# A change to a kernel

A Trainium2 kernel in raw Bass for eight cores. Each change is traced through the code before it is run; then its result is given, and at the end why.

## The inputs

From the reference program:

~~~python
kernel_name = 'mk_seq_postln_d1_jaxref_1024_a810b8'
def setup_inputs(seed: int = 0):
    np.random.seed(seed)
    _w = jnp.asarray
    def _L0_attn_setup():
        import jax, jax.numpy as jnp
        import numpy as np
        D_MODEL = 1024
        NUM_HEADS = 16
        B, S = (1, 4096)
        key = jax.random.key(seed)
        kx, kq, kk, kv, ko = jax.random.split(key, 5)
        std = (1.0 / D_MODEL) ** 0.5
        def trunc(k):
            return std * jax.random.truncated_normal(k, -3.0, 3.0, (D_MODEL, D_MODEL), dtype=jnp.float32)
        return {'x': jax.random.normal(kx, (B, S, D_MODEL), dtype=jnp.float32), 'W_Q': trunc(kq), 'W_K': trunc(kk), 'W_V': trunc(kv), 'W_O': trunc(ko)}
    _L0_attn_in = _L0_attn_setup()
    def _L0_ffn_setup():
        import jax, jax.numpy as jnp
        import numpy as np
        DIM = 1024
        HID = 2816
        E = 8
        TOP_K = 2
        EPS = 1e-06
        def _rmsnorm(x, w):
            var = jnp.mean(jnp.square(x), axis=-1, keepdims=True)
            return x * jax.lax.rsqrt(var + EPS) * w
        key = jax.random.key(seed)
        ks = jax.random.split(key, 5)
        x = jax.random.normal(ks[0], (4, 2048, DIM), dtype=jnp.float32)
        norm_weight = jnp.ones((DIM,), dtype=jnp.float32)
        router_weight = jax.random.normal(ks[1], (E, DIM), dtype=jnp.float32) * 0.02
        gate_up_weight = jax.random.normal(ks[2], (E, 2 * HID, DIM), dtype=jnp.float32) * (0.02 / np.sqrt(E))
        down_weight = jax.random.normal(ks[3], (E, DIM, HID), dtype=jnp.float32) * (0.02 / np.sqrt(E))
        residual_alpha = jnp.float32(1.0)
        return {'x': x, 'norm_weight': norm_weight, 'router_weight': router_weight, 'gate_up_weight': gate_up_weight, 'down_weight': down_weight, 'residual_alpha': residual_alpha}
    _L0_ffn_in = _L0_ffn_setup()
    _d = {
        "L0_attn_x": _L0_attn_in["x"],
        "L0_attn_W_Q": _L0_attn_in["W_Q"],
        "L0_attn_W_K": _L0_attn_in["W_K"],
        "L0_attn_W_V": _L0_attn_in["W_V"],
        "L0_attn_W_O": _L0_attn_in["W_O"],
        "L0_ffn_norm_weight": _L0_ffn_in["norm_weight"],
        "L0_ffn_router_weight": _L0_ffn_in["router_weight"],
        "L0_ffn_gate_up_weight": _L0_ffn_in["gate_up_weight"],
        "L0_ffn_down_weight": _L0_ffn_in["down_weight"],
        "L0_ffn_residual_alpha": _L0_ffn_in["residual_alpha"],
    }
    _x0 = _d["L0_attn_x"]
    _d["L0_attn_x"] = jax.random.normal(jax.random.fold_in(jax.random.key(seed), 1), (4, 4096, 1024), dtype=_x0.dtype)
    del _x0
    return _d
~~~

## The kernel

This version passes the check below. Parts that the changes do not touch are left out, as marked.

~~~python
import numpy as np
import concourse.bass as bass
import concourse.mybir as mybir
from concourse.bass_utils import run_bass_kernel_spmd
F32 = mybir.dt.float32
BF16 = mybir.dt.bfloat16
I32 = mybir.dt.int32
AF = mybir.ActivationFunctionType
ALU = mybir.AluOpType
AX = mybir.AxisListType
D = 1024
S = 4096
B = 4
HID = 2816
E = 8
TOK = 2048
HC = HID // 128
NT = TOK // 128
def steps_of(s):
    full = [[(c, 0, 512, 0)] for c in range(8 * s + 1)] + [[(8 * s + 4, 0, 512, 0)]]
    return full + [[(8 * s + 1, 128, 384, 0)], [(8 * s + 5, 128, 384, 0)],
                   [(8 * s + 2, 256, 256, 0), (8 * s + 6, 256, 256, 256)],
                   [(8 * s + 3, 384, 128, 0), (8 * s + 7, 384, 128, 128)]]
STEPS = [(s, k, p) for s in range(4) for k, p in enumerate(steps_of(s))]
NST = len(STEPS)
S0 = [sum(len(steps_of(x)) for x in range(s)) for s in range(5)]
NPAIR = 8
SHIFT = 36.0
LAST_ROW = {False: ("R", 7), True: ("R", 11)}
UNITS_AT = {
    (0, 4): [("K", 0)],
    (1, 4): [("K", 1)], (1, 6): [("K", 2)], (1, 8): [("K", 3)], (1, 10): [("K", 4)], (1, 12): [("K", 5)],
    (2, 4): [("K", 6)], (2, 5): [("R", 0)], (2, 6): [("K", 7)], (2, 7): [("R", 1)], (2, 8): [("Q", 0)], (2, 9): [("R", 2)],
    (2, 10): [("Q", 1)], (2, 11): [("R", 3)], (2, 12): [("Q", 2)], (2, 13): [("R", 4)], (2, 14): [("Q", 3)], (2, 15): [("R", 5)],
    (2, 16): [("V", 0)], (2, 17): [("R", 6)], (2, 18): [("R", 7)], (2, 19): [("V", 1)], (2, 21): [("V", 2)],
    (3, 4): [("R", 8)], (3, 5): [("V", 3)], (3, 6): [("R", 9)], (3, 8): [("R", 10)], (3, 9): [("V", 4)], (3, 10): [("R", 11)],
    (3, 13): [("V", 5)], (3, 14): [("B", 0)], (3, 17): [("V", 6)], (3, 21): [("V", 7)],
}
LN_STEPS = {1: (7, 9, 11, 13), 2: (8, 12, 16, 20), 3: (8, 12, 16, 20)}
WO_STEPS = {1: (4, 5, 6, 7, 8, 9, 10, 11), 2: (4, 6, 8, 10, 12, 14, 16, 18), 3: (4, 6, 8, 10, 12, 14, 16, 18)}
TR_STEPS = {5: 0, 7: 1, 9: 2, 11: 3, 13: 4, 15: 5, 17: 6, 19: 7}
LG_STEPS = {9: 0, 13: 1, 17: 2, 20: 3}
TAIL = [("W", 0, 24), ("T", 0, 16), ("W", 0, 25), ("T", 0, 17), ("W", 0, 26), ("W", 0, 27), ("L", 0, 8), ("T", 0, 18), ("N", 0, 12),
        ("T", 0, 19), ("W", 0, 28), ("W", 0, 29), ("L", 0, 9), ("T", 0, 20), ("N", 0, 13), ("T", 0, 21), ("W", 0, 30), ("W", 0, 31),
        ("L", 0, 10), ("T", 0, 22), ("N", 0, 14), ("T", 0, 23), ("T", 0, 24), ("L", 0, 11), ("T", 0, 25), ("N", 0, 15)] + [
            ("T", 0, 26), ("L", 0, 12), ("T", 0, 27), ("T", 0, 28), ("L", 0, 13), ("T", 0, 29), ("T", 0, 30), ("L", 0, 14), ("T", 0, 31), ("L", 0, 15)]
def units_at(j, s, k):
    if j < NPAIR - 1:
        return [(u, j + 1, 8 * (j % 2) + i if u == "V" else i) for u, i in UNITS_AT.get((s, k), [])
                if u != "V" or j < NPAIR - 2]
    out = []
    if s > 0 and k in WO_STEPS[s]:
        out.append(("W", 0, 8 * (s - 1) + WO_STEPS[s].index(k)))
    if s > 1 and k in TR_STEPS:
        out.append(("T", 0, 8 * (s - 2) + TR_STEPS[k]))
    if s > 1 and k in LG_STEPS:
        out.append(("L", 0, 4 * (s - 2) + LG_STEPS[k]))
    return out
def first_units():
    out = []
    for hw in range(8):
        out.append(("K", 0, hw))
        if hw % 2 == 0:
            out.append(("Q", 0, hw // 2))
        out += [("V", 0, 2 * hw), ("V", 0, 2 * hw + 1), ("R", 0, hw)]
        if hw % 2 == 0:
            out.append(("R", 0, 8 + hw // 2))
    return out + [("B", 0, 0)]
UNO = {}
UEND = []
for u_ in first_units():
    UNO[u_] = len(UNO)
NFIRST = len(UNO)
for j_ in range(NPAIR):
    for s_, k_, _ in STEPS:
        for u_ in units_at(j_, s_, k_):
            UNO[u_] = len(UNO)
        if k_ == S0[s_ + 1] - S0[s_] - 1:
            UEND.append(len(UNO))
for u_ in TAIL:
    if u_[0] != "N":
        UNO[u_] = len(UNO)
NUNIT = len(UNO)
ROWS = [u for u in UNO if u[0] == "R"]
ROWNO = {u: i for i, u in enumerate(ROWS)}
def token_index(half):
    return np.concatenate([np.arange(128) + 128 * (8 * w + 2 * i + half) for w in range(4) for i in range(4)])
NBIG, NSML = 8, 7
ORDER = [0] + [t for i in range(NSML) for t in (i + 1, NBIG + i)]
TILES = [(512 * t, 512) if t < NBIG else (512 * NBIG + 256 * (t - NBIG), 256) for t in ORDER]
SLOTS = 512 * NBIG + 256 * NSML
ROWS0 = [sum(n // 128 for _, n in TILES[:i]) for i in range(len(TILES) + 1)]
RG = 18
RW = 28
NEV = 3
TURN_AT = [6, 10, 14, 18]
STG = [hc for hc in range(HC) if hc not in (1, 5, 9, 13, 16, 20)]
NSTG = len(STG)
C_IOTA, C_TIE, C_THR, C_HC, C_LOW, C_ID2 = 0, 8, 16, 32, 54, 118
NCST = 120
def build_nc():
    nc = bass.Bass("TRN2", target_bir_lowering=False)
    xw = nc.dram_tensor("xw", [8 * 128, 8 * 512], F32, kind="ExternalInput").ap()
    xo = nc.dram_tensor("xo", [TOK, D], F32, kind="ExternalInput").ap()
    wqk = nc.dram_tensor("wqk", [8 * 128, 2 * D], F32, kind="ExternalInput").ap()
    wv = nc.dram_tensor("wv", [4 * 128, 8 * 256], F32, kind="ExternalInput").ap()
    wo = nc.dram_tensor("wo", [128, 8 * D], F32, kind="ExternalInput").ap()
    am = nc.dram_tensor("am", [128, 256], F32, kind="ExternalInput").ap()
    rtt = nc.dram_tensor("rtt", [128, 8 * E], F32, kind="ExternalInput").ap()
    nwt = nc.dram_tensor("nwt", [128, 8], F32, kind="ExternalInput").ap()
    idn = nc.dram_tensor("idn", [128, 128], F32, kind="ExternalInput").ap()
    blk = nc.dram_tensor("blk", [128, 2], F32, kind="ExternalInput").ap()
    nwb = nc.dram_tensor("nwb", [128, D], F32, kind="ExternalInput").ap()
    alb = nc.dram_tensor("alb", [128, 1], F32, kind="ExternalInput").ap()
    wgu = nc.dram_tensor("wgu", [E * HID, 2 * D], F32, kind="ExternalInput").ap()
    wdn = nc.dram_tensor("wdn", [E * HID, D], F32, kind="ExternalInput").ap()
    cst = nc.dram_tensor("cst", [128, NCST], F32, kind="ExternalInput").ap()
    tri = nc.dram_tensor("tri", [128, 256], F32, kind="ExternalInput").ap()
    xres = nc.dram_tensor("xres", [TOK, D], F32, kind="Internal").ap()
    xs = nc.dram_tensor("xs", [SLOTS, D], BF16, kind="Internal").ap()
    wgub = nc.dram_tensor("wgub", [E * NSTG * 128, 2 * D], BF16, kind="Internal").ap()
    wdnb = nc.dram_tensor("wdnb", [E * NSTG * 128, D], BF16, kind="Internal").ap()
    ys = nc.dram_tensor("ys", [SLOTS, D], F32, kind="Internal").ap()
    out = nc.dram_tensor("out", [TOK, D], F32, kind="ExternalOutput").ap()
    cur = [(nc.sbuf_base + 63) // 64 * 64]
    def place(name, shape, dt):
        off = (cur[0] + 63) // 64 * 64
        cur[0] = off + int(np.prod(shape[1:])) * (2 if dt == BF16 else 4)
        assert cur[0] <= nc.sbuf_top, name
        return nc.alloc_sbuf_tensor_at(name, shape, dt, offset=off).ap()
    def place_at(name, shape, dt, off):
        assert off + int(np.prod(shape[1:])) * (2 if dt == BF16 else 4) <= nc.sbuf_top, name
        return nc.alloc_sbuf_tensor_at(name, shape, dt, offset=off).ap()
# ... lines 134 to 157 left out
    xsb = place("xsb", [128, 8 * 4096], BF16)
    y_sb = place("y_sb", [128, 8 * TOK], BF16)
    oK = (cur[0] + 63) // 64 * 64
    kT, qT, vv = [], [], []
    for i in range(2):
        kT.append(place(f"kT{i}", [128, S], BF16))
        qT.append(place(f"qT{i}", [128, TOK], BF16))
        vv.append(place(f"vv{i}", [128, 32 * 384], BF16))
    pt = [place(f"pt{i}", [128, 1024], BF16) for i in range(3)]
    oW = (cur[0] + 63) // 64 * 64
    wqkb = [place(f"wqkb{i}", [128, 2 * D], BF16) for i in range(2)]
    wvb = [place(f"wvb{i}", [128, 8 * 256], BF16) for i in range(2)]
    sq = [place(f"sq{i}", [128, 512], BF16) for i in range(2)]
    oL = (cur[0] + 63) // 64 * 64
    lnS = place("lnS", [128, 512], F32)
    rden = place("rden", [128, 512], F32)
    endA = cur[0]
    cur[0] = oY
    wob = place("wob", [128, 8 * D], BF16)
# ... lines 177 to 201 left out
    sc = [nc.alloc_psum_tensor(f"sc{i}", [128, 1024], F32).ap() for i in range(2)]
    pa = [nc.alloc_psum_tensor(f"pa{i}", [128, 1024], F32).ap() for i in range(2)]
    pb = [t[:, h * 512:(h + 1) * 512] for t in sc + pa for h in range(2)]
    turned = pb[7].bitcast(BF16)
    def vones(buf, c, hh):
        o = c * 384 + hh // 2 * 192 + hh % 2 * 64
        return vv[buf][:, o:o + 128]
    def sem(name):
        return nc.alloc_semaphore(name=name)
    l_x = [sem(f"l_x{i}") for i in range(8)]
    l_wqk = [sem(f"l_wqk{i}") for i in range(2)]
    l_wv = [sem(f"l_wv{i}") for i in range(2)]
# ... lines 214 to 237 left out
    p_u1 = sem("p_u1")
    p_qk = sem("p_qk")
    p_pv = sem("p_pv")
# ... lines 241 to 248 left out
    a_lnl = sem("a_lnl")
    a_rl = sem("a_rl")
# ... lines 251 to 257 left out
    v_const = sem("v_const")
    v_u1 = sem("v_u1")
    v_msk = sem("v_msk")
    v_dg = sem("v_dg")
    v_bm = sem("v_bm")
    v_bound = sem("v_bound")
    v_y = sem("v_y")
    v_z1 = sem("v_z1")
    v_var = sem("v_var")
    v_xh = sem("v_xh")
# ... lines 268 to 281 left out
    NQK = NPAIR * NST
    ST = [stat[:, i * NT:(i + 1) * NT] for i in range(10)]
    sA, sB, nmean, ssq, lnv, rstd, msq, lnm, r2s = ST[:9]
    def col(a, tt):
        return a[:, tt:tt + 1]
    def masked_no(n):
        j, i = n // NST, n % NST
        s, k, _ = STEPS[i]
        d = max(0, k - 8 * s + 1)
        return 32 * j + 8 * s + (0, 1, 2, 3, 4, 6, 8)[d]
    def unit_bank(slot, u):
        return pb[4 + 2 * ((slot + 1) % 2) + u % 2]
    def tensor_program(e):
        def unit(slot, key):
            kind, j, i = key
            u = UNO[key]
            o = unit_bank(slot, u)
            if u >= 2:
                e.wait_ge(v_u1, u - 1)
            if slot >= 1:
                e.wait_ge(v_y, 2 * slot)
            if kind == "K" or kind == "Q":
                hw = i if kind == "K" else 2 * i
                c0 = D if kind == "K" else 0
                e.wait_ge(l_wqk[j % 2], 16 * (j // 2 + 1))
                e.wait_ge(l_x[hw], 16)
                for dc in range(8):
                    m = e.matmul(o[:, :], wqkb[j % 2][:, c0 + dc * 128:c0 + (dc + 1) * 128],
                                 xsb[:, hw * 4096 + dc * 512:hw * 4096 + (dc + 1) * 512], start=(dc == 0), stop=(dc == 7))
            elif kind == "V":
                g = j // 2 if j == 0 else (j + 1) // 2
                e.wait_ge(l_wv[g % 2], 16 * (g // 2 + 1))
                e.wait_ge(l_x[i // 2], 16)
                for t in range(2):
                    x0 = i // 2 * 4096 + i % 2 * 256 + t * 128
                    for dc in range(8):
                        m = e.matmul(o[:, t * 256:(t + 1) * 256], xsb[:, x0 + dc * 512:x0 + dc * 512 + 128],
                                     wvb[g % 2][:, dc * 256:(dc + 1) * 256], start=(dc == 0), stop=(dc == 7))
            elif kind == "R":
                r = ROWNO[key]
                if r == 0:
                    e.wait_ge(l_blk, 16)
                e.wait_ge(g_sq, r + 1)
                m = e.matmul(o[0:2, :], blkb[:, :], sq[r % 2][:, :], start=True, stop=True)
            elif kind == "B":
                e.wait_ge(v_dg, j + 1)
                m = e.matmul(o[:, 0:2], ones2[:, :], kqm[:, 14:16], start=True, stop=True)
            elif kind == "T":
                tt, half = i // 2, i % 2
                if i == 0:
                    e.wait_ge(l_idn, 16)
                e.wait_ge(v_xh, tt + 1)
                for b in range(4):
                    m = e.transpose(o[:, b * 128:(b + 1) * 128],
                                    xh[tt % 8][:, half * 512 + b * 128:half * 512 + (b + 1) * 128], ident[:, :])
            elif kind == "L":
                e.wait_ge(v_u1, UNO[("T", 0, 2 * i + 1)] + 1)
                for dc in range(8):
                    m = e.matmul(o[:, 0:E], xhT[i % 2][:, dc * 128:(dc + 1) * 128], wrt[:, dc * E:(dc + 1) * E],
                                 start=(dc == 0), stop=(dc == 7))
            else:
                tt, half = i // 2, i % 2
                if i == 0:
                    e.wait_ge(l_wot, 16)
                if i % 8 == 0:
                    e.wait_ge(v_y, 2 * (4 * 7 + tt // 4 + 1))
                for ic in range(8):
                    m = e.matmul(o[:, :], y_sb[:, ic * TOK + tt * 128:ic * TOK + (tt + 1) * 128],
                                 wob[:, ic * D + half * 512:ic * D + half * 512 + 512], start=(ic == 0), stop=(ic == 7))
            m.then_inc(p_u1, 1)
        def scores(n):
            j, i = n // NST, n % NST
            s, k, parts = STEPS[i]
            if n >= 2:
                e.wait_ge(a_exp, n - 1)
            if i == 0:
                e.wait_ge(v_u1, max(UNO[("K", j, 7)], UNO[("Q", j, 3)]) + 1)
            for x, (c, q0, w, c0) in enumerate(parts):
                for hh in range(2):
                    m = e.matmul(sc[n % 2][:, hh * 512 + c0:hh * 512 + c0 + w],
                                 kT[j % 2][hh * 64:(hh + 1) * 64, c * 128:(c + 1) * 128],
                                 qT[j % 2][hh * 64:(hh + 1) * 64, s * 512 + q0:s * 512 + q0 + w], start=True, stop=True)
            m.then_inc(p_qk, 1)
        def values(n):
            j, i = n // NST, n % NST
            s, k, parts = STEPS[i]
            slot = 4 * j + s
            e.wait_ge(a_exp, n + 1)
            if k >= 8 * s:
                e.wait_ge(v_msk, masked_no(n))
            if k == 0:
                e.wait_ge(v_u1, UEND[slot - 1] if slot > 0 else NFIRST)
                if slot >= 2:
                    e.wait_ge(v_y, 2 * (slot - 1))
            last = i + 1 == S0[s + 1]
            for x, (c, q0, w, c0) in enumerate(parts):
                for hh in range(2):
                    m = e.matmul(pa[slot % 2][:, hh * 512 + q0:hh * 512 + 512], vones(j // 2 % 2, c, 2 * (j % 2) + hh),
                                 pt[n % 3][:, hh * 512 + c0:hh * 512 + c0 + w], start=(k == 0 and x == 0),
                                 stop=(last and x == len(parts) - 1))
            m.then_inc(p_pv, 1)
        e.wait_ge(v_const, 1)
        for key in first_units():
            unit(-1, key)
        scores(0)
        for n in range(NQK):
            j, i = n // NST, n % NST
            s, k, _ = STEPS[i]
            if n + 1 < NQK:
                scores(n + 1)
            for key in units_at(j, s, k):
                unit(4 * j + s, key)
            if n > 0:
                values(n - 1)
        values(NQK - 1)
        e.wait_ge(a_exp, NQK)
        for key in TAIL:
            if key[0] != "N":
                unit(32, key)
        e.wait_ge(l_tri, 16)
        e.wait_ge(v_m, 1)
        e.matmul(pb[4][:, 0:128], trib[:, 0:128], mbf[:, :], start=True, stop=True).then_inc(p_rank, 1)
        e.matmul(pb[5][:, 0:128], trib[:, 128:256], mbf[:, :], start=True, stop=True).then_inc(p_rank, 1)
        def turn(r):
            e.wait_ge(l_row[r % 4], 16 * (r // 4 + 1))
            if r > 0:
                e.wait_ge(v_xt, r)
            for dc in range(8):
                m = e.transpose(turned[:, dc * 128:(dc + 1) * 128], xrow[r % 4][:, dc * 128:(dc + 1) * 128], idb[:, :])
            m.then_inc(p_tr, 1)
# ... lines 412 to 449 left out
    def scalar_program(e):
        def bound(j):
            b = bnd[j % 2]
            e.wait_ge(v_bm, j + 1)
            e.activation(b[:, 1:2], b[:, 0:1], AF.Ln, bias=smalls[:, 2:3]).then_inc(a_bl, 1)
            e.wait_ge(a_bl, j + 1)
            e.activation(b[:, 2:3], b[:, 1:2], AF.Exp, scale=0.5).then_inc(a_bd, 1)
        def denominator(slot):
            e.wait_ge(p_pv, slot // 4 * NST + S0[slot % 4 + 1])
            if slot >= 1:
                e.wait_ge(a_rl, slot)
            e.activation(lnS[0:64, :], pa[slot % 2][64:128, 0:512], AF.Ln).then_inc(a_lnl, 1)
            e.activation(lnS[64:128, :], pa[slot % 2][0:64, 512:1024], AF.Ln).then_inc(a_lnl, 1)
            e.wait_ge(a_lnl, 2 * slot + 2)
            if slot >= 1:
                e.wait_ge(v_y, 2 * slot)
            e.activation(rden[:, :], lnS[:, :], AF.Exp, scale=-1.0).then_inc(a_rl, 1)
        def moments(tt):
            e.wait_ge(v_z1, tt + 1)
            if tt >= 1:
                e.wait_ge(a_ssq, tt)
            e.activation(sqd1[:, :], xh[tt % 8][:, :], AF.Square, bias=col(nmean, tt), accum_out=col(ssq, tt)).then_inc(a_ssq, 1)
            e.wait_ge(a_ssq, tt + 1)
            e.activation(col(lnv, tt), col(ssq, tt), AF.Ln, scale=1.0 / D, bias=smalls[:, 0:1]).then_inc(a_lnv, 1)
            e.wait_ge(a_lnv, 2 * tt + 1)
            e.activation(col(rstd, tt), col(lnv, tt), AF.Exp, scale=-0.5).then_inc(a_rstd, 1)
            e.wait_ge(v_var, tt + 1)
            e.activation(col(lnm, tt), col(msq, tt), AF.Ln, scale=1.0 / D, bias=smalls[:, 1:2]).then_inc(a_lnv, 1)
            e.wait_ge(a_lnv, 2 * tt + 2)
            e.activation(col(r2s, tt), col(lnm, tt), AF.Exp, scale=-0.5).then_inc(a_rstd, 1)
        bound(0)
        for n in range(NQK):
            j, i = n // NST, n % NST
            s, k, parts = STEPS[i]
            w = sum(p[2] for p in parts)
            e.wait_ge(p_qk, n + 1)
            if n >= 3:
                e.wait_ge(p_pv, n - 2)
            if i == 0:
                e.wait_ge(v_bound, j + 1)
            e.activation(pt[n % 3].rearrange("p (h q) -> p h q", h=2)[:, :, 0:w],
                         sc[n % 2].rearrange("p (h q) -> p h q", h=2)[:, :, 0:w], AF.Exp, scale=0.125,
                         bias=bnd[j % 2][:, 3:4]).then_inc(a_exp, 1)
            if k == 1 and n > 1:
                denominator(4 * j + s - 1)
            if (s, k) == (3, 17) and j < NPAIR - 1:
                bound(j + 1)
            if j == NPAIR - 1 and s > 0 and k in LN_STEPS[s]:
                moments(4 * (s - 1) + LN_STEPS[s].index(k))
        denominator(4 * NPAIR - 1)
        for tt in range(12, 16):
            moments(tt)
        n = 2 * NT
        e.wait_ge(v_lg, 1)
        e.activation(rw[1][:, :], rw[0][:, :], AF.Exp).then_inc(a_ue, 1)
        for i, (base, nn) in enumerate(TILES):
            for hc in range(HC):
                g = HC * i + hc
# ... lines 508 to 511 left out
        for tt in range(NT):
# ... lines 513 to 521 left out
            e.wait_ge(a_lnv, n)
            e.activation(rs[3][:, tt % 3:tt % 3 + 1], rs[2][:, tt % 3:tt % 3 + 1], AF.Exp, scale=-0.5).then_inc(a_rstd, 1)
            e.wait_ge(v_rstd, tt + 1)
            if tt >= 2:
# ... lines 526 to 528 left out
    def vector_program(e):
        steps = [0]
        def step(op):
            steps[0] += 1
            op.then_inc(v_step, 1)
            e.wait_ge(v_step, steps[0])
        e.memset(ones2[:, :], 1.0)
        e.memset(smalls[:, 0:1], 1e-5)
# ... lines 537 to 542 left out
        e.engine_nop().then_inc(v_const, 1)
        def unit(slot, key):
            kind, j, i = key
            u = UNO[key]
            o = unit_bank(slot, u)
            e.wait_ge(p_u1, u + 1)
            if kind == "K":
                if j >= 2:
                    e.wait_ge(p_qk, (j - 1) * NST)
                e.tensor_copy(kT[j % 2][:, i * 512:(i + 1) * 512], o[:, :]).then_inc(v_u1, 1)
            elif kind == "Q":
                if j >= 2:
                    e.wait_ge(p_qk, (j - 1) * NST)
                e.tensor_copy(qT[j % 2][:, i * 512:(i + 1) * 512], o[:, :]).then_inc(v_u1, 1)
            elif kind == "V":
                g = j // 2 if j == 0 else (j + 1) // 2
                if g >= 2:
                    e.wait_ge(p_pv, 2 * (g - 1) * NST)
                e.tensor_copy(vv[g % 2][:, 2 * i * 384:(2 * i + 2) * 384].rearrange("p (c a w) -> p c a w", c=4, a=3)[:, :, 0:3:2, :],
                              o.rearrange("p (c a w) -> p c a w", c=4, a=2)).then_inc(v_u1, 1)
            elif kind == "R":
                if i == 0 and j > 0:
                    e.wait_ge(p_u1, UNO[("B", j - 1, 0)] + 1)
                e.tensor_reduce(kqm[:, i:i + 1], o[0:2, :], axis=AX.X, op=ALU.max).then_inc(v_u1, 1)
                if (kind, i) == LAST_ROW[j > 0]:
                    e.wait_ge(v_u1, u + 1)
                    step(e.tensor_reduce(kqm[:, 12:13], kqm[:, 0:8], axis=AX.X, op=ALU.max))
                    step(e.tensor_reduce(kqm[:, 13:14], kqm[:, 8:12], axis=AX.X, op=ALU.max))
                    step(e.tensor_tensor(kqm[:, 12:13], kqm[:, 12:13], kqm[:, 13:14], ALU.mult))
                    e.tensor_scalar(kqm[:, 14:16], cs[0:2, C_ID2:C_ID2 + 2], kqm[:, 12:13], None, ALU.mult).then_inc(v_dg, 1)
            elif kind == "B":
                if j >= 2:
                    e.wait_ge(a_exp, (j - 1) * NST)
                e.tensor_reduce(bnd[j % 2][:, 0:1], o[:, 0:2], axis=AX.X, op=ALU.max).then_inc(v_u1, 1)
                e.engine_nop().then_inc(v_bm, 1)
            elif kind == "T":
                tt, half = i // 2, i % 2
                if tt >= 2:
                    e.wait_ge(p_u1, UNO[("L", 0, tt - 2)] + 1)
                e.tensor_copy(xhT[tt % 2][:, half * 512:half * 512 + 512], o[:, :]).then_inc(v_u1, 1)
            elif kind == "L":
                e.wait_ge(a_rstd, 2 * i + 2)
                e.tensor_scalar(lgs[:, i * E:(i + 1) * E], o[:, 0:E], col(r2s, i), None, ALU.mult).then_inc(v_u1, 1)
            else:
                tt, half = i // 2, i % 2
                if half == 0:
                    e.wait_ge(l_xo[tt % 2], 16 * (tt // 2 + 1))
                    if tt >= 8:
                        e.wait_ge(l_xres, 16 * (tt - 7))
                        e.wait_ge(p_u1, UNO[("T", 0, 2 * (tt - 8) + 1)] + 1)
                e.scalar_tensor_tensor(xh[tt % 8][:, half * 512:half * 512 + 512], o[:, :], 1.0,
                                       xot[tt % 2][:, half * 512:half * 512 + 512], ALU.mult, ALU.add,
                                       accum_out=col(sA if half == 0 else sB, tt)).then_inc(v_u1, 1)
                if half == 1:
                    e.wait_ge(v_u1, u + 1)
                    step(e.tensor_scalar(col(nmean, tt), col(sA, tt), col(sB, tt), -1.0 / D, ALU.add, ALU.mult))
                    e.engine_nop().then_inc(v_z1, 1)
        def minus_bound(j):
            e.wait_ge(a_bd, j + 1)
            e.tensor_scalar(bnd[j % 2][:, 3:4], bnd[j % 2][:, 2:3], -0.125, SHIFT, ALU.mult, ALU.add).then_inc(v_bound, 1)
        def weighted(slot):
            j, s = slot // 4, slot % 4
            e.wait_ge(a_rl, slot + 1)
            for hh in range(2):
                e.tensor_tensor(y_sb[hh * 64:(hh + 1) * 64, j * TOK + s * 512:j * TOK + (s + 1) * 512],
                                pa[slot % 2][hh * 64:(hh + 1) * 64, hh * 512:(hh + 1) * 512],
                                rden[hh * 64:(hh + 1) * 64, :], ALU.mult).then_inc(v_y, 1)
        def normed(tt):
            e.wait_ge(a_rstd, 2 * tt + 1)
            e.tensor_scalar(col(msq, tt), col(ssq, tt), col(rstd, tt), col(rstd, tt), ALU.mult, ALU.mult).then_inc(v_var, 1)
            e.tensor_scalar(xh[tt % 8][:, :], xh[tt % 8][:, :], col(nmean, tt), col(rstd, tt), ALU.add, ALU.mult).then_inc(v_xh, 1)
            e.wait_ge(a_rstd, 2 * tt + 2)
            e.wait_ge(v_xh, tt + 1)
            e.scalar_tensor_tensor(ntok[:, tt * D:(tt + 1) * D], xh[tt % 8][:, :], col(r2s, tt), nwsb[:, :],
                                   ALU.mult, ALU.mult).then_inc(v_ntok, 1)
        e.wait_ge(l_cst, 16)
        for key in first_units():
            unit(-1, key)
        minus_bound(0)
        e.wait_ge(l_am, 16)
        for n in range(NQK):
            j, i = n // NST, n % NST
            s, k, parts = STEPS[i]
            slot = 4 * j + s
            for x, (c, q0, w, c0) in enumerate(parts):
                if k >= 8 * s:
                    m0 = 0 if c % 8 < 4 else 128
                    e.wait_ge(a_exp, n + 1)
                    p3 = pt[n % 3].rearrange("p (h q) -> p h q", h=2)[:, :, c0:c0 + 128]
                    e.tensor_tensor(p3, p3, amb[:, m0:m0 + 128].unsqueeze(1).to_broadcast([128, 2, 128]), ALU.mult).then_inc(v_msk, 1)
            for key in units_at(j, s, k):
                unit(slot, key)
            if k == 2 and n > 2:
                weighted(slot - 1)
            if (s, k) == (3, 19) and j < NPAIR - 1:
                minus_bound(j + 1)
            if j == NPAIR - 1 and s == 0 and k == 3:
                e.wait_ge(l_nw, 16)
                e.wait_ge(l_rt, 32)
                for dc in range(8):
                    e.tensor_scalar(wrt[:, dc * E:(dc + 1) * E], wrt[:, dc * E:(dc + 1) * E], nwtb[:, dc:dc + 1], None, ALU.mult)
            if j == NPAIR - 1 and s > 0 and k in LN_STEPS[s]:
                normed(4 * (s - 1) + LN_STEPS[s].index(k))
        weighted(4 * NPAIR - 1)
        for key in TAIL:
            if key[0] == "N":
                normed(key[2])
            else:
                unit(32, key)
        e.wait_ge(v_u1, NUNIT)
        e.wait_ge(l_al, 16)
        step(e.tensor_scalar(alsb[:, :], alsb[:, :], -0.5, 2.0, ALU.max, ALU.min))
        step(e.tensor_scalar_mul(alsb[:, :], alsb[:, :], 0.5))
        def t3(a):
            return a.rearrange("p (t e) -> p t e", e=E)
        def over_e(a):
            return a.unsqueeze(2).to_broadcast([128, NT, E])
        def over_t(a):
            return a.unsqueeze(1).to_broadcast([128, NT, E])
# ... lines 662 to 696 left out
        def s8(i):
            return rs[i][:, 0:E]
        full, rem, key, tmp, give, cf, sm, cum = [s8(i) for i in range(8)]
# ... lines 700 to 740 left out
        slot = rw[7]
# ... lines 742 to 751 left out
        def turned_out(i, tq):
            n = TILES[i][1]
            e.wait_ge(p_tr, ROWS0[i] + tq + 1)
            if i >= 2:
                e.wait_ge(p_u, HC * (i - 1))
            e.tensor_copy(xt[i % 2][:, 0:8 * n].rearrange("p (c t) -> p c t", c=8)[:, :, tq * 128:(tq + 1) * 128],
                          turned.rearrange("p (c t) -> p c t", c=8)).then_inc(v_xt, 1)
# ... lines 759 to 779 left out
        def shift(tt):
            k = tt % 3
            e.wait_ge(a_rstd, 2 * NT + tt + 1)
            e.tensor_tensor(rs[4][:, k:k + 1], rs[0][:, 2 * k:2 * k + 1], rs[3][:, k:k + 1], ALU.mult).then_inc(v_rstd, 1)
        for tt in range(NT):
# ... lines 785 to 798 left out
    def gpsimd_program(e):
        def load_wqk(j):
            e.dma_start(out=wqkb[j % 2][:, :], in_=wqk[j * 128:(j + 1) * 128, :]).then_inc(l_wqk[j % 2], 16)
        def load_wv(g):
            e.dma_start(out=wvb[g % 2][:, :], in_=wv[g * 128:(g + 1) * 128, :]).then_inc(l_wv[g % 2], 16)
        def load_x(hw):
            e.dma_start(out=xsb[:, hw * 4096:(hw + 1) * 4096], in_=xw[hw * 128:(hw + 1) * 128, :]).then_inc(l_x[hw], 16)
        def stage(i):
            ex, k, part = i // (2 * NSTG), i // 2 % NSTG, i % 2
            r0, r1 = (ex * HC + STG[k]) * 128, (ex * NSTG + k) * 128
            if part == 0:
                e.dma_start(out=wgub[r1:r1 + 128, :], in_=wgu[r0:r0 + 128, :]).then_inc(l_stg, 16)
            else:
                e.dma_start(out=wdnb[r1:r1 + 128, :], in_=wdn[r0:r0 + 128, :]).then_inc(l_stg, 16)
# ... lines 813 to 817 left out
        for hw in range(2, 8):
# ... lines 819 to 824 left out
        def square(key):
            _, j, i = key
            r = ROWNO[key]
            src = UNO[("K", j, i)] if i < 8 else UNO[("Q", j, i - 8)]
            e.wait_ge(v_u1, src + 1)
            if r >= 2:
                e.wait_ge(p_u1, UNO[ROWS[r - 2]] + 1)
            t = kT[j % 2][:, i * 512:(i + 1) * 512] if i < 8 else qT[j % 2][:, (i - 8) * 512:(i - 7) * 512]
            e.tensor_tensor(sq[r % 2][:, :], t, t, ALU.mult).then_inc(g_sq, 1)
        for key in ROWS[0:12]:
            square(key)
        staged = 0
        for n in range(NQK):
            j, i = n // NST, n % NST
            s, k, _ = STEPS[i]
            if n == (NPAIR - 1) * NST:
                e.wait_ge(p_u1, UNO[("K", 7, 7)] + 1)
                e.wait_ge(p_u1, UNO[("Q", 7, 3)] + 1)
                e.dma_start(out=wob.rearrange("p (c n) -> p c n", c=8), in_=wo.rearrange("p (c n) -> p c n", c=8)).then_inc(l_wot, 16)
            while staged < min((n + 1) * 2 * E * NSTG // (NQK - 24), 2 * E * NSTG):
                if n > 0:
                    e.wait_ge(p_pv, n)
                stage(staged)
                staged += 1
            for kind, jn, i in units_at(j, s, k):
                if kind == "K" or kind == "Q":
                    square(("R", jn, i if kind == "K" else 8 + i))
                if (kind, i) == ("Q", 3) and jn <= NPAIR - 2:
                    load_wqk(jn + 1)
                    if jn % 2 == 0 and jn + 2 <= 6:
                        e.wait_ge(p_u1, UNO[("V", jn - 2, 15)] + 1)
                        load_wv(jn // 2 + 1)
        e.wait_ge(v_idx, 1)
        e.wait_ge(l_xres, 16 * NT)
        def rows_of(g, table, staged):
            i, hc = g // HC, g % HC
            if hc in STG:
                k = NSTG * ORDER[i] + STG.index(hc)
                return staged, widxs[:, k:k + 1]
            k = HC * ORDER[i] + hc
            return table, widx[:, k:k + 1]
        def load_gu(g):
            if g >= RG:
                e.wait_ge(p_u, g - RG + 1)
            table, rows = rows_of(g, wgu, wgub)
            e.indirect_dma_start(out=gu[g % RG][:, :], out_offset=None, in_=table,
                                 in_offset=bass.IndirectOffsetOnAxis(ap=rows, axis=0)).then_inc(l_gu[g % RG], 16)
        def load_wd(w):
            if w >= RW:
                i = (w - RW) // HC
                e.wait_ge(p_d, 2 * ROWS0[i + 1])
            table, rows = rows_of(w, wdn, wdnb)
            e.indirect_dma_start(out=wd[w % RW][:, :], out_offset=None, in_=table,
                                 in_offset=bass.IndirectOffsetOnAxis(ap=rows, axis=0)).then_inc(l_wd[w % RW], 16)
        e.wait_ge(v_pos, 1)
        e.wait_ge(l_zero, 16)
        for tt in range(NT):
# ... lines 882 to 886 left out
        NG = HC * len(TILES)
# ... lines 888 to 896 left out
        for k in range(NEV):
            e.wait_ge(l_ys[k], 16 * len(range(k, ROWS0[-1], NEV)))
        for tt in range(NT):
            if tt >= 3:
# ... lines 901 to 905 left out
    def sync_program(e):
        e.dma_start(out=cs[:, :], in_=cst[:, :]).then_inc(l_cst, 16)
        e.wait_ge(v_const, 1)
        e.wait_ge(l_x[7], 16)
        e.dma_start(out=xs.rearrange("(p r) (a b) -> p (r a) b", p=128, b=256),
                    in_=zt.unsqueeze(1).to_broadcast([128, SLOTS // 128 * 4, 256])).then_inc(l_zero, 16)
        e.dma_start(out=alsb[:, :], in_=alb[:, :]).then_inc(l_al, 16)
        e.dma_start(out=wrt[:, :], in_=rtt[:, :]).then_inc(l_rt, 16)
        e.dma_start(out=nwtb[:, :], in_=nwt[:, :]).then_inc(l_rt, 16)
        e.wait_ge(p_u1, UNO[("K", 7, 7)] + 1)
        e.wait_ge(p_u1, UNO[("Q", 7, 3)] + 1)
        e.dma_start(out=nwsb[:, :], in_=nwb[:, :]).then_inc(l_nw, 16)
        e.dma_start(out=ident[:, :], in_=idn[:, :]).then_inc(l_idn, 16)
        for i in range(2):
            e.dma_start(out=xot[i][:, :], in_=xo[i * 128:(i + 1) * 128, :]).then_inc(l_xo[i], 16)
        for tt in range(NT):
# ... lines 922 to 926 left out
        def load_rows(i):
            base, n = TILES[i]
            for tq in range(n // 128):
                r = ROWS0[i] + tq
                if r >= 4:
                    e.wait_ge(p_tr, r - 3)
                e.dma_start(out=xrow[r % 4][:, :], in_=xs[base + tq * 128:base + (tq + 1) * 128, :]).then_inc(l_row[r % 4], 16)
# ... lines 934 to 937 left out
        for i, (base, n) in enumerate(TILES):
            if i + 2 < len(TILES):
                load_rows(i + 2)
            for tq in range(n // 128):
                r = ROWS0[i] + tq
                e.wait_ge(v_ev, 2 * (r + 1))
                e.dma_start(out=ys[base + tq * 128:base + (tq + 1) * 128, :], in_=ev[r % NEV][:, :]).then_inc(l_ys[r % NEV], 16)
        e.wait_ge(p_u, HC * len(TILES))
        for tt in range(NT + 2):
            if tt < NT:
# ... lines 948 to 958 left out
        def _(e):
            sync_program(e)
        @block.gpsimd
        def _(e):
            gpsimd_program(e)
        @block.vector
        def _(e):
            vector_program(e)
        @block.scalar
        def _(e):
            scalar_program(e)
        @block.tensor
        def _(e):
            tensor_program(e)
# ... lines 973 to 1018 left out
~~~

## The check

Each version is built for the chip and then run in the instruction-level simulator with its race detector on. The run must end, and the outputs must be finite and agree with the reference within bounds. A version can fail by a data race, a semaphore race, a deadlock, NaN or inf, wrong values, a read of memory that it has not written, or a refusal by the build. The simulator fills memory that was never written with NaN and refuses most reads of bytes that still belong to an earlier tile. The race detector takes semaphore waits and drains, with what follows from them, as order. Queue order serves between TensorE's matmuls and transposes, except in the row-tile case below; on another engine it does not order a compute instruction's write after an earlier compute instruction's read, whatever the distance. It also counts as data races, when nothing orders them, two engines on one PSUM bank and 32-partition quadrant, reads included; two matmuls from different row tiles of one tiling mode into one bank and quadrant; and two Pool instructions in which different Q7 cores both read or both write the same 16 partitions, the cores being counted from each operand's start partition. A wait on an engine's compute instruction covers its earlier compute instructions. Most reads of SBUF or PSUM bytes last written under another tensor's name are refused, padding included.

## Change 1, to the kernel above

~~~diff
--- before.py
+++ after.py
@@ -27,35 +27,41 @@
 NPAIR = 8
 SHIFT = 36.0
 LAST_ROW = {False: ("R", 7), True: ("R", 11)}
-UNITS_AT = {
-    (0, 4): [("K", 0)],
-    (1, 4): [("K", 1)], (1, 6): [("K", 2)], (1, 8): [("K", 3)], (1, 10): [("K", 4)], (1, 12): [("K", 5)],
-    (2, 4): [("K", 6)], (2, 5): [("R", 0)], (2, 6): [("K", 7)], (2, 7): [("R", 1)], (2, 8): [("Q", 0)], (2, 9): [("R", 2)],
-    (2, 10): [("Q", 1)], (2, 11): [("R", 3)], (2, 12): [("Q", 2)], (2, 13): [("R", 4)], (2, 14): [("Q", 3)], (2, 15): [("R", 5)],
-    (2, 16): [("V", 0)], (2, 17): [("R", 6)], (2, 18): [("R", 7)], (2, 19): [("V", 1)], (2, 21): [("V", 2)],
-    (3, 4): [("R", 8)], (3, 5): [("V", 3)], (3, 6): [("R", 9)], (3, 8): [("R", 10)], (3, 9): [("V", 4)], (3, 10): [("R", 11)],
-    (3, 13): [("V", 5)], (3, 14): [("B", 0)], (3, 17): [("V", 6)], (3, 21): [("V", 7)],
-}
-LN_STEPS = {1: (7, 9, 11, 13), 2: (8, 12, 16, 20), 3: (8, 12, 16, 20)}
-WO_STEPS = {1: (4, 5, 6, 7, 8, 9, 10, 11), 2: (4, 6, 8, 10, 12, 14, 16, 18), 3: (4, 6, 8, 10, 12, 14, 16, 18)}
-TR_STEPS = {5: 0, 7: 1, 9: 2, 11: 3, 13: 4, 15: 5, 17: 6, 19: 7}
-LG_STEPS = {9: 0, 13: 1, 17: 2, 20: 3}
-TAIL = [("W", 0, 24), ("T", 0, 16), ("W", 0, 25), ("T", 0, 17), ("W", 0, 26), ("W", 0, 27), ("L", 0, 8), ("T", 0, 18), ("N", 0, 12),
-        ("T", 0, 19), ("W", 0, 28), ("W", 0, 29), ("L", 0, 9), ("T", 0, 20), ("N", 0, 13), ("T", 0, 21), ("W", 0, 30), ("W", 0, 31),
-        ("L", 0, 10), ("T", 0, 22), ("N", 0, 14), ("T", 0, 23), ("T", 0, 24), ("L", 0, 11), ("T", 0, 25), ("N", 0, 15)] + [
-            ("T", 0, 26), ("L", 0, 12), ("T", 0, 27), ("T", 0, 28), ("L", 0, 13), ("T", 0, 29), ("T", 0, 30), ("L", 0, 14), ("T", 0, 31), ("L", 0, 15)]
-def units_at(j, s, k):
-    if j < NPAIR - 1:
-        return [(u, j + 1, 8 * (j % 2) + i if u == "V" else i) for u, i in UNITS_AT.get((s, k), [])
-                if u != "V" or j < NPAIR - 2]
+PAIR_UNITS = ["K0", "K1 K2 R0 K3 R1 K4 R2", "K5 R3 K6 R4 K7 R5 Q0 R6 Q1 R7 Q2 R8 Q3 R9",
+              "V0 R10 V1 R11 V2 V3 V4 B0 V5 V6 V7"]
+LAST_TILES = [[], [0, 1], [2, 3, 4, 5], [6, 7, 8, 9, 10, 11]]
+PARTS = {"K": 4, "Q": 4, "V": 4, "W": 4}
+def tile_units(tt):
+    out = [("W", 0, 2 * tt), ("T", 0, 2 * (tt - 2)), ("W", 0, 2 * tt + 1), ("T", 0, 2 * (tt - 2) + 1), ("L", 0, tt - 3)]
+    return [u for u in out if u[2] >= 0]
+def slot_units(j, s):
+    if j == NPAIR - 1:
+        return [u for tt in LAST_TILES[s] for u in tile_units(tt)]
     out = []
-    if s > 0 and k in WO_STEPS[s]:
-        out.append(("W", 0, 8 * (s - 1) + WO_STEPS[s].index(k)))
-    if s > 1 and k in TR_STEPS:
-        out.append(("T", 0, 8 * (s - 2) + TR_STEPS[k]))
-    if s > 1 and k in LG_STEPS:
-        out.append(("L", 0, 4 * (s - 2) + LG_STEPS[k]))
+    for w in PAIR_UNITS[s].split():
+        if w[0] != "V" or j < NPAIR - 2:
+            out.append((w[0], j + 1, 8 * (j % 2) + int(w[1:]) if w[0] == "V" else int(w[1:])))
     return out
+def plan():
+    at = [[] for _ in range(NPAIR * NST)]
+    for j in range(NPAIR):
+        for s in range(4):
+            parts = [(u, q) for u in slot_units(j, s) for q in range(PARTS.get(u[0], 1))]
+            steps = list(range(3 if j < NPAIR - 1 else 5, S0[s + 1] - S0[s]))
+            for x, p in enumerate(parts):
+                at[j * NST + S0[s] + steps[x * len(steps) // len(parts)]].append(p)
+    return at
+UNITS_AT = plan()
+def ended_at(n):
+    return [u for u, q in UNITS_AT[n] if q == PARTS.get(u[0], 1) - 1]
+LN_AT = {n + 1: u[2] // 2 for n in range(NPAIR * NST) for u in ended_at(n) if u[0] == "W" and u[2] % 2 == 1}
+TAIL = []
+for tt_ in range(12, 16):
+    for u_ in tile_units(tt_):
+        TAIL.append(u_)
+        if u_ == ("W", 0, 2 * tt_) and tt_ > 12:
+            TAIL.append(("N", 0, tt_ - 1))
+TAIL += [("T", 0, 28), ("N", 0, 15), ("T", 0, 29), ("L", 0, 13), ("T", 0, 30), ("T", 0, 31), ("L", 0, 14), ("L", 0, 15)]
 def first_units():
     out = []
     for hw in range(8):
@@ -73,7 +79,7 @@
 NFIRST = len(UNO)
 for j_ in range(NPAIR):
     for s_, k_, _ in STEPS:
-        for u_ in units_at(j_, s_, k_):
+        for u_ in ended_at(j_ * NST + S0[s_] + k_):
             UNO[u_] = len(UNO)
         if k_ == S0[s_ + 1] - S0[s_] - 1:
             UEND.append(len(UNO))
@@ -169,8 +175,8 @@
     wvb = [place(f"wvb{i}", [128, 8 * 256], BF16) for i in range(2)]
     sq = [place(f"sq{i}", [128, 512], BF16) for i in range(2)]
     oL = (cur[0] + 63) // 64 * 64
-    lnS = place("lnS", [128, 512], F32)
-    rden = place("rden", [128, 512], F32)
+    num = place("num", [128, 512], F32)
+    den = place("den", [128, 512], F32)
     endA = cur[0]
     cur[0] = oY
     wob = place("wob", [128, 8 * D], BF16)
@@ -261,6 +267,8 @@
     v_dg = sem("v_dg")
     v_bm = sem("v_bm")
     v_bound = sem("v_bound")
+    v_den = sem("v_den")
+    v_num = sem("v_num")
     v_y = sem("v_y")
     v_z1 = sem("v_z1")
     v_var = sem("v_var")
@@ -293,30 +301,36 @@
         return pb[4 + 2 * ((slot + 1) % 2) + u % 2]
     def tensor_program(e):
         def unit(slot, key):
+            for q in range(PARTS.get(key[0], 1)):
+                unit_part(slot, key, q)
+        def unit_part(slot, key, q):
             kind, j, i = key
             u = UNO[key]
             o = unit_bank(slot, u)
-            if u >= 2:
-                e.wait_ge(v_u1, u - 1)
-            if slot >= 1:
-                e.wait_ge(v_y, 2 * slot)
+            if q == 0:
+                if u >= 2:
+                    e.wait_ge(v_u1, u - 1)
+                if slot >= 1:
+                    e.wait_ge(v_num, 2 * slot)
             if kind == "K" or kind == "Q":
                 hw = i if kind == "K" else 2 * i
                 c0 = D if kind == "K" else 0
-                e.wait_ge(l_wqk[j % 2], 16 * (j // 2 + 1))
-                e.wait_ge(l_x[hw], 16)
-                for dc in range(8):
+                if q == 0:
+                    e.wait_ge(l_wqk[j % 2], 16 * (j // 2 + 1))
+                    e.wait_ge(l_x[hw], 16)
+                for dc in range(2 * q, 2 * q + 2):
                     m = e.matmul(o[:, :], wqkb[j % 2][:, c0 + dc * 128:c0 + (dc + 1) * 128],
                                  xsb[:, hw * 4096 + dc * 512:hw * 4096 + (dc + 1) * 512], start=(dc == 0), stop=(dc == 7))
             elif kind == "V":
                 g = j // 2 if j == 0 else (j + 1) // 2
-                e.wait_ge(l_wv[g % 2], 16 * (g // 2 + 1))
-                e.wait_ge(l_x[i // 2], 16)
-                for t in range(2):
-                    x0 = i // 2 * 4096 + i % 2 * 256 + t * 128
-                    for dc in range(8):
-                        m = e.matmul(o[:, t * 256:(t + 1) * 256], xsb[:, x0 + dc * 512:x0 + dc * 512 + 128],
-                                     wvb[g % 2][:, dc * 256:(dc + 1) * 256], start=(dc == 0), stop=(dc == 7))
+                if q == 0:
+                    e.wait_ge(l_wv[g % 2], 16 * (g // 2 + 1))
+                    e.wait_ge(l_x[i // 2], 16)
+                t = q // 2
+                x0 = i // 2 * 4096 + i % 2 * 256 + t * 128
+                for dc in range(4 * (q % 2), 4 * (q % 2) + 4):
+                    m = e.matmul(o[:, t * 256:(t + 1) * 256], xsb[:, x0 + dc * 512:x0 + dc * 512 + 128],
+                                 wvb[g % 2][:, dc * 256:(dc + 1) * 256], start=(dc == 0), stop=(dc == 7))
             elif kind == "R":
                 r = ROWNO[key]
                 if r == 0:
@@ -341,14 +355,15 @@
                                  start=(dc == 0), stop=(dc == 7))
             else:
                 tt, half = i // 2, i % 2
-                if i == 0:
+                if i == 0 and q == 0:
                     e.wait_ge(l_wot, 16)
-                if i % 8 == 0:
-                    e.wait_ge(v_y, 2 * (4 * 7 + tt // 4 + 1))
-                for ic in range(8):
+                if i % 8 == 0 and q == 0:
+                    e.wait_ge(v_y, 4 * 7 + tt // 4 + 1)
+                for ic in range(2 * q, 2 * q + 2):
                     m = e.matmul(o[:, :], y_sb[:, ic * TOK + tt * 128:ic * TOK + (tt + 1) * 128],
                                  wob[:, ic * D + half * 512:ic * D + half * 512 + 512], start=(ic == 0), stop=(ic == 7))
-            m.then_inc(p_u1, 1)
+            if q == PARTS.get(kind, 1) - 1:
+                m.then_inc(p_u1, 1)
         def scores(n):
             j, i = n // NST, n % NST
             s, k, parts = STEPS[i]
@@ -372,7 +387,7 @@
             if k == 0:
                 e.wait_ge(v_u1, UEND[slot - 1] if slot > 0 else NFIRST)
                 if slot >= 2:
-                    e.wait_ge(v_y, 2 * (slot - 1))
+                    e.wait_ge(v_num, 2 * (slot - 1))
             last = i + 1 == S0[s + 1]
             for x, (c, q0, w, c0) in enumerate(parts):
                 for hh in range(2):
@@ -389,8 +404,8 @@
             s, k, _ = STEPS[i]
             if n + 1 < NQK:
                 scores(n + 1)
-            for key in units_at(j, s, k):
-                unit(4 * j + s, key)
+            for key, q in UNITS_AT[n]:
+                unit_part(4 * j + s, key, q)
             if n > 0:
                 values(n - 1)
         values(NQK - 1)
@@ -455,15 +470,10 @@
             e.wait_ge(a_bl, j + 1)
             e.activation(b[:, 2:3], b[:, 1:2], AF.Exp, scale=0.5).then_inc(a_bd, 1)
         def denominator(slot):
-            e.wait_ge(p_pv, slot // 4 * NST + S0[slot % 4 + 1])
-            if slot >= 1:
-                e.wait_ge(a_rl, slot)
-            e.activation(lnS[0:64, :], pa[slot % 2][64:128, 0:512], AF.Ln).then_inc(a_lnl, 1)
-            e.activation(lnS[64:128, :], pa[slot % 2][0:64, 512:1024], AF.Ln).then_inc(a_lnl, 1)
-            e.wait_ge(a_lnl, 2 * slot + 2)
-            if slot >= 1:
-                e.wait_ge(v_y, 2 * slot)
-            e.activation(rden[:, :], lnS[:, :], AF.Exp, scale=-1.0).then_inc(a_rl, 1)
+            e.wait_ge(v_den, 2 * (slot + 1))
+            e.activation(den[:, :], den[:, :], AF.Ln).then_inc(a_lnl, 1)
+            e.wait_ge(a_lnl, slot + 1)
+            e.activation(den[:, :], den[:, :], AF.Exp, scale=-1.0).then_inc(a_rl, 1)
         def moments(tt):
             e.wait_ge(v_z1, tt + 1)
             if tt >= 1:
@@ -490,12 +500,15 @@
             e.activation(pt[n % 3].rearrange("p (h q) -> p h q", h=2)[:, :, 0:w],
                          sc[n % 2].rearrange("p (h q) -> p h q", h=2)[:, :, 0:w], AF.Exp, scale=0.125,
                          bias=bnd[j % 2][:, 3:4]).then_inc(a_exp, 1)
-            if k == 1 and n > 1:
+            if k == 3 and n > 3:
                 denominator(4 * j + s - 1)
-            if (s, k) == (3, 17) and j < NPAIR - 1:
+            if (s, k) == (3, 22) and j < NPAIR - 1:
                 bound(j + 1)
-            if j == NPAIR - 1 and s > 0 and k in LN_STEPS[s]:
-                moments(4 * (s - 1) + LN_STEPS[s].index(k))
+            if n in LN_AT:
+                moments(LN_AT[n])
+        for tt in range(12):
+            if tt not in [LN_AT[n] for n in LN_AT if n < NQK]:
+                moments(tt)
         denominator(4 * NPAIR - 1)
         for tt in range(12, 16):
             moments(tt)
@@ -600,13 +613,18 @@
         def minus_bound(j):
             e.wait_ge(a_bd, j + 1)
             e.tensor_scalar(bnd[j % 2][:, 3:4], bnd[j % 2][:, 2:3], -0.125, SHIFT, ALU.mult, ALU.add).then_inc(v_bound, 1)
+        def sums_out(slot):
+            e.wait_ge(p_pv, slot // 4 * NST + S0[slot % 4 + 1])
+            e.tensor_copy(den[0:64, :], pa[slot % 2][64:128, 0:512]).then_inc(v_den, 1)
+            e.tensor_copy(den[64:128, :], pa[slot % 2][0:64, 512:1024]).then_inc(v_den, 1)
+        def values_out(slot):
+            e.tensor_copy(num[0:64, :], pa[slot % 2][0:64, 0:512]).then_inc(v_num, 1)
+            e.tensor_copy(num[64:128, :], pa[slot % 2][64:128, 512:1024]).then_inc(v_num, 1)
         def weighted(slot):
             j, s = slot // 4, slot % 4
             e.wait_ge(a_rl, slot + 1)
-            for hh in range(2):
-                e.tensor_tensor(y_sb[hh * 64:(hh + 1) * 64, j * TOK + s * 512:j * TOK + (s + 1) * 512],
-                                pa[slot % 2][hh * 64:(hh + 1) * 64, hh * 512:(hh + 1) * 512],
-                                rden[hh * 64:(hh + 1) * 64, :], ALU.mult).then_inc(v_y, 1)
+            e.wait_ge(v_num, 2 * (slot + 1))
+            e.tensor_tensor(y_sb[:, j * TOK + s * 512:j * TOK + (s + 1) * 512], num[:, :], den[:, :], ALU.mult).then_inc(v_y, 1)
         def normed(tt):
             e.wait_ge(a_rstd, 2 * tt + 1)
             e.tensor_scalar(col(msq, tt), col(ssq, tt), col(rstd, tt), col(rstd, tt), ALU.mult, ALU.mult).then_inc(v_var, 1)
@@ -630,19 +648,28 @@
                     e.wait_ge(a_exp, n + 1)
                     p3 = pt[n % 3].rearrange("p (h q) -> p h q", h=2)[:, :, c0:c0 + 128]
                     e.tensor_tensor(p3, p3, amb[:, m0:m0 + 128].unsqueeze(1).to_broadcast([128, 2, 128]), ALU.mult).then_inc(v_msk, 1)
-            for key in units_at(j, s, k):
+            if k == 1 and n > 1:
+                sums_out(slot - 1)
+            if k == 2 and n > 2:
+                values_out(slot - 1)
+            for key in ended_at(n):
                 unit(slot, key)
-            if k == 2 and n > 2:
+            if k == 4 and n > 4:
                 weighted(slot - 1)
-            if (s, k) == (3, 19) and j < NPAIR - 1:
+            if (s, k) == (3, 24) and j < NPAIR - 1:
                 minus_bound(j + 1)
             if j == NPAIR - 1 and s == 0 and k == 3:
                 e.wait_ge(l_nw, 16)
                 e.wait_ge(l_rt, 32)
                 for dc in range(8):
                     e.tensor_scalar(wrt[:, dc * E:(dc + 1) * E], wrt[:, dc * E:(dc + 1) * E], nwtb[:, dc:dc + 1], None, ALU.mult)
-            if j == NPAIR - 1 and s > 0 and k in LN_STEPS[s]:
-                normed(4 * (s - 1) + LN_STEPS[s].index(k))
+            if n - 1 in LN_AT:
+                normed(LN_AT[n - 1])
+        for tt in range(12):
+            if tt not in [LN_AT[n - 1] for n in range(NQK) if n - 1 in LN_AT]:
+                normed(tt)
+        sums_out(4 * NPAIR - 1)
+        values_out(4 * NPAIR - 1)
         weighted(4 * NPAIR - 1)
         for key in TAIL:
             if key[0] == "N":
@@ -846,7 +873,7 @@
                     e.wait_ge(p_pv, n)
                 stage(staged)
                 staged += 1
-            for kind, jn, i in units_at(j, s, k):
+            for kind, jn, i in ended_at(n):
                 if kind == "K" or kind == "Q":
                     square(("R", jn, i if kind == "K" else 8 + i))
                 if (kind, i) == ("Q", 3) and jn <= NPAIR - 2:
~~~

### Trace

1. The hunks, in order.
- Schedule tables: `PAIR_UNITS`, `LAST_TILES`, `PARTS`, `plan()`, `UNITS_AT[n]`, `ended_at(n)`, `LN_AT` and a new `TAIL` replace the fixed step tables. Unit order (`UNO`), `UEND` and row order change.
- SBUF: `lnS`, `rden` become `num`, `den`, same shapes and F32. New semaphores `v_den`, `v_num`.
- TensorE: `unit_part` cuts K, Q, V, W units into four parts with waits at `q == 0` and `p_u1` at the last part. `v_y` waits become `v_num`; W's `v_y` count becomes `4 * 7 + tt // 4 + 1`.
- ScalarE: `denominator` works in place on `den` at k == 3; `bound` moves to step 22; `moments` runs at `n in LN_AT`, with a catch-up loop.
- VectorE: `sums_out` at k == 1, `values_out` at k == 2, `weighted` at k == 4, `minus_bound` at 24; `normed` runs at `n - 1 in LN_AT`, with a catch-up loop.
- Pool: the square loop walks `ended_at(n)`.

2. Step counts: `steps_of(s)` has 6, 14, 22, 30 entries, so S0 = [0, 6, 20, 42, 72] and NST = 72, NQK = 576. These are used below.

3. `den` and `num`: does `sums_out(slot)` overwrite `den` while `weighted(slot-1)` still reads it? Both are on VectorE, so queue order does not serve. `weighted(slot-1)` sits at k == 4 of the slot. A later mask in the same slot (s = 0: k == 5) increments `v_msk`, and the last `values` waits `v_msk >= masked_no(n)`, which for the last step is 32j + 8s + 8, the final mask. `sums_out` waits the resulting `p_pv`. The chain weighted, mask, values, `sums_out` covers the read, and likewise `num`. ScalarE's Ln waits `v_den` at 2(slot+1), Exp waits `a_lnl` at slot+1, and `weighted` waits `a_rl` and `v_num`, so read-after-write is covered too.

4. PSUM: units of a slot write the `pa` half that the previous slot accumulated in. At `q == 0` they wait `v_num >= 2 * slot`; for slot 1 that is 2, both copies of `values_out(0)`. Those follow `sums_out(0)` on VectorE, and a wait on an engine's compute instruction covers its earlier compute instructions. Accumulating again in that half waits `v_num` at 2(slot-1) and `v_u1` at `UEND[slot-1]`. The copies are F32 and at most one PSUM input each; `weighted` now has two SBUF inputs both starting at partition 0. No conflict arises here.

5. Splitting a unit: could another `start` clear its partial sums? The Trainium skill's PSUM page says a first matmul clears only its own bank over the quadrants written. Parts run in unit order, alternate units alternate banks by `u % 2`, and in-between `scores` and `values` write other banks. In V, the group for t = 0 ends before t = 1 starts. All parts of a unit stay within one slot.

6. Pool: staging waits `p_pv >= n` before that iteration's squares. Could an R unit need a square of its own step? In slot 1 there are 19 parts on 11 steps: K1 ends at index 1, K2 at 4, R0 is at 4, K3 ends at 6, R1 is at 7, K4 ends at 9, R2 at 10. R1 needs K1, R2 needs K2, both earlier. In slot 2, R9 (x = 34, index 18) needs Q1 (x = 23, index 12). Square r waits row r - 2, which always stands ahead in TensorE order or right after its source unit. The two-unit lag prevents a cycle there.

7. Bounds: B0 falls at step 3 + 22*27//35 = 19 normally, and at step 3 + 18 = 21 in pair 6, where V is absent. `bound` at 22 and `minus_bound` at 24 come afterwards. V's `g` and the `load_wv` conditions match the same keys: jn = 4 waits ("V", 2, 15), which pair 1 produces.

8. The `v_y` count: `weighted` now increments once per slot. W0 waits 29, given by `weighted(28)` in slot 29 at k == 4; W starts at step 5. W24 waits 32, given by `weighted(31)` before the tail. The numbers agree.

9. The last pair's layernorm: where do `moments` and `normed` fall? For slot 29 (j = 7, s = 1) `LAST_TILES[1]` is [0, 1]; the T and L entries have negative indices and are filtered, leaving W0, W1, W2, W3, 16 parts over steps 5 to 13 (9 steps). W1's last part is x = 7, 7*9//16 = 3, hence step k = 8, n = 504 + 6 + 8 = 518. So `LN_AT[519] = 0`.
ScalarE calls `moments(0)` at n = 519 (k = 9). VectorE calls `normed(0)` where `n - 1 in LN_AT`, at n = 520 (k = 10).

10. Does `moments(0)` need `normed(0)`? It does: after the rstd Exp it has `e.wait_ge(v_var, tt + 1)`, 1 here, and `v_var` is incremented in `normed` by the `msq` instruction. So ScalarE stops at n = 519, having issued exps 0 to 519: `a_exp` reaches 520 and no more.

11. Can VectorE reach `normed(0)` at n = 520? Its iteration first runs the mask code. For s = 1, `k >= 8 * s` is 10 >= 8, true, with part (9, 128, 384, 0). It executes `e.wait_ge(a_exp, n + 1)`, that is 521. Exp number 520 is issued by ScalarE only at the top of iteration 520, after `moments(0)` returns. ScalarE waits VectorE's `v_var`; VectorE waits ScalarE's `a_exp`. Neither queue can pass its wait.

12. Could an earlier increment open it? `v_z1` for tile 0 comes at VectorE step 518, so `moments(0)` does start and gets as far as the `v_var` wait. No earlier `normed` call exists; the catch-up loops stand after the whole loop. The removed schedule placed both in one step, where the mask needed only the exp that precedes `moments`. The new offset of one removes that. In unmasked steps the offset is harmless: scores for n + 1 and units need only earlier exps.

13. Remaining places: the catch-up does cover tile 11. W23 ends at x = 63, 63*25//66 = 23, step 28, so `moments(11)` is at 575 and `normed(11)` falls after the loop. Tiles end about four steps apart in slots 30 and 31, so no `LN_AT` key collides. The left-out parts of scalar_program and sync_program do not stand between the two waits.

14. Weighing: steps 3 to 8 give no fault before pair 7. The cycle at n = 519 and 520 is independent of timing, since it follows from the program order of two queues. The forecast is a deadlock, found when the simulator stops.

Verdict before the run: it deadlocks (chance of passing: 3 in 100).

### Result

The version deadlocked.

~~~text
DeadlockException: Deadlock detected!
simulate(): machine quiescent with 5 timeline(s) still parked — deadlock:
  Core 0: ACT waits for DVE, DVE waits for ACT.
  Core 0: ACT is stuck at I-8771 (EventSemaphore, just before kernel.py:487): v_var (Sem223) is 0 and must be >= 1. DVE I-4898 (TensorScalarPtr, kernel.py:630) would add 1, but comes 3 instructions after I-4895, where DVE is stuck; 15 more instructions would add to it.
  Core 0: DVE is stuck at I-4895 (EventSemaphore, just before kernel.py:650): a_exp (Sem203) is 520 and must be >= 521. ACT I-8777 (Activation, kernel.py:500) would add 1, but comes 6 instructions after I-8771, where ACT is stuck; 55 more instructions would add to it.
  Core 0: PE is stuck at I-16703 (EventSemaphore, just before kernel.py:376): a_exp (Sem203) is 520 and must be >= 521. ACT I-8777 (Activation, kernel.py:500) would add 1, but comes 6 instructions after I-8771, where ACT is stuck; 55 more instructions would add to it.
  Core 0: SP is stuck at I-213 (EventSemaphore, just before kernel.py:953): v_xh (Sem224) is 0 and must be >= 1. DVE I-4899 (TensorScalarPtr, kernel.py:631) would add 1, but comes 4 instructions after I-4895, where DVE is stuck; 15 more instructions would add to it.
  Core 0: PL is stuck at I-1316 (EventSemaphore, just before kernel.py:839): p_pv (Sem195) is 520 and must be >= 521. PE I-16717 (Matmult, kernel.py:394) would add 1, but comes 14 instructions after I-16703, where PE is stuck; 55 more instructions would add to it.
~~~

## Trying a fix

Steps 10 and 11 found it: ACT's `v_var` wait is `moments(0)` at n = 519, DVE's `a_exp` >= 521 is the mask of iteration 520, ahead of `normed(0)`. `normed` must run in its `moments` iteration, and the catch-up list must follow it.

~~~diff
--- before.py
+++ after.py
@@ -664,8 +664,8 @@
                 for dc in range(8):
                     e.tensor_scalar(wrt[:, dc * E:(dc + 1) * E], wrt[:, dc * E:(dc + 1) * E], nwtb[:, dc:dc + 1], None, ALU.mult)
-            if n - 1 in LN_AT:
-                normed(LN_AT[n - 1])
+            if n in LN_AT:
+                normed(LN_AT[n])
         for tt in range(12):
-            if tt not in [LN_AT[n - 1] for n in range(NQK) if n - 1 in LN_AT]:
+            if tt not in [LN_AT[n] for n in LN_AT if n < NQK]:
                 normed(tt)
         sums_out(4 * NPAIR - 1)
~~~

`normed(0)` now runs at 519, where the mask needs only `a_exp` >= 520, given before `moments(0)`. Units of iteration n need exps up to n - 1. Tile 11 has key 575, so its `normed` moves into the loop and the catch-up list must include it, or it would run twice. The T units of a tile stand two tiles later, so `v_xh` comes in time. The left-out SP lines and a race hidden by the early stop remain as risks; a pass is likely. Chance of passing: 85 in 100.

The patched version passed the check.

The run confirms that the cycle is gone and that no second fault lay behind it; the patched version was not run on a chip. The patch cures the fault and gives up the one-iteration offset between `moments` and `normed`. "`normed` must run in its `moments` iteration" is too strong: a call ahead of iteration 520's mask would also give `v_var` in time.

## Why change 1 failed

The deciding rule comes from the code: each queue runs in order, and here each wait stands ahead of the instruction that the other one needs, so neither can be met.

The original kernel has the same `v_var` wait, but `LN_STEPS` put `moments` and `normed` in one iteration, where the mask needed only the exp already issued.

A chip would hang too; the Trainium skill's hang page lists unsatisfiable semaphore waits as a cause.

The trace in hindsight. The forecast was right, and by the true cause; steps 9 to 11 decided it. One side claim is false. Step 1 says "row order change": the R units keep the order R0 to R11 in pairs 1 to 7, before and after, and pair 0 takes its order from `first_units`, which the change leaves alone, so `ROWS` is unchanged; only `UNO` and `UEND` move. The other counts hold on recount. Step 13 leans on left-out lines only to say that they do not stand between the two waits, which the message bears out. The trace named no second fault, and the patched version, which keeps the lines of steps 3 to 8, passed the whole check.

To carry over. When a change moves one engine's half of a two-way handshake to a later loop step, list every wait that this engine's loop body meets before reaching that half, and check that none needs an instruction queued behind the other engine's wait, in masked as well as plain steps.
